# A change to a kernel

A Trainium2 kernel in Tile for eight cores. Each change is traced through the code before it is run; then its result is given, and at the end why.

## The inputs

From the reference program:

~~~python
kernel_name = 'mk_prb_d1_jaxref_r4_e89807'
_drawn_inputs = setup_float32
def setup_float32(seed: int=0):
    np.random.seed(seed)
    _w = jnp.asarray
    def _L0_attn_setup():
        import jax, jax.numpy as jnp
        import numpy as np
        B, T, D, H, R = (1, 1024, 256, 16, 64)
        HD = D // H
        STD = 0.02
        def _low_rank_proj(x, a, b):
            mid = jnp.einsum('btd,hdr->bhtr', x, a)
            return jnp.einsum('bhtr,hrd->bhtd', mid, b)
        key = jax.random.key(0)
        ks = jax.random.split(key, 8)
        return {'hidden_states': jax.random.normal(ks[0], (B, T, D), jnp.float32), 'q_a': STD * jax.random.normal(ks[1], (H, D, R), jnp.float32), 'q_b': STD * jax.random.normal(ks[2], (H, R, HD), jnp.float32), 'k_a': STD * jax.random.normal(ks[3], (H, D, R), jnp.float32), 'k_b': STD * jax.random.normal(ks[4], (H, R, HD), jnp.float32), 'v_w': STD * jax.random.normal(ks[5], (D, D), jnp.float32), 'v_b': jnp.zeros((D,), jnp.float32), 'o_w': STD * jax.random.normal(ks[6], (D, D), jnp.float32), 'o_b': jnp.zeros((D,), jnp.float32)}
    _L0_attn_in = _L0_attn_setup()
    def _L0_ffn_setup():
        import jax, jax.numpy as jnp
        import numpy as np
        N_EXPERT_CAPACITY = 2
        key = jax.random.key(0)
        k1, k2, k3, k4 = jax.random.split(key, 4)
        B, S, D, E, F = (8, 256, 256, 8, 512)
        x = jax.random.normal(k1, (B, S, D), dtype=jnp.float32)
        choice_w = jax.random.uniform(k2, (E, D), dtype=jnp.float32, minval=-1.0, maxval=1.0) * (1.0 / np.sqrt(D))
        w1 = jax.random.uniform(k3, (E, D, F), dtype=jnp.float32, minval=-1.0, maxval=1.0) * (1.0 / np.sqrt(D))
        w2 = jax.random.uniform(k4, (E, F, D), dtype=jnp.float32, minval=-1.0, maxval=1.0) * (1.0 / np.sqrt(F))
        return {'x': x, 'choice_w': choice_w, 'w1': w1, 'w2': w2}
    _L0_ffn_in = _L0_ffn_setup()
    _d = {'L0_attn_hidden_states': _L0_attn_in['hidden_states'], 'L0_attn_q_a': _L0_attn_in['q_a'], 'L0_attn_q_b': _L0_attn_in['q_b'], 'L0_attn_k_a': _L0_attn_in['k_a'], 'L0_attn_k_b': _L0_attn_in['k_b'], 'L0_attn_v_w': _L0_attn_in['v_w'], 'L0_attn_v_b': _L0_attn_in['v_b'], 'L0_attn_o_w': _L0_attn_in['o_w'], 'L0_attn_o_b': _L0_attn_in['o_b'], 'L0_ffn_choice_w': _L0_ffn_in['choice_w'], 'L0_ffn_w1': _L0_ffn_in['w1'], 'L0_ffn_w2': _L0_ffn_in['w2']}
    _x0 = _d['L0_attn_hidden_states']
    _d['L0_attn_hidden_states'] = jax.random.normal(jax.random.fold_in(jax.random.key(0), 1), (16, 512, 256), dtype=_x0.dtype)
    del _x0
    return _d
def setup_float32(seed=0):
    import zlib
    import numpy as np
    out = dict(_drawn_inputs(seed))
    spreads = {'L0_attn_v_b': (0.0, 0.292), 'L0_attn_o_b': (0.0, 0.1)}
    factors = {'L0_attn_q_a': 8.0,
     'L0_attn_q_b': 8.0,
     'L0_attn_k_a': 8.0,
     'L0_attn_k_b': 8.0,
     'L0_attn_v_w': 4.8}
    for name, (base, spread) in spreads.items():
        noise = np.random.default_rng([zlib.crc32(name.encode()), seed]).standard_normal(out[name].shape)
        drawn = base * np.exp(spread * noise) if base else spread * noise
        out[name] = jnp.asarray(drawn.astype(out[name].dtype))
    for name, factor in factors.items():
        out[name] = (out[name] * factor).astype(out[name].dtype)
    return out
def setup_inputs():
    return {k: jnp.asarray(v).astype(jnp.bfloat16) for k, v in setup_float32(0).items()}
~~~

## The kernel

This version passes the check below.

~~~python
from concourse.libnrt import PhysicalAddress
from concourse.replica_groups import get_dma_mask_from_physical, logical_to_physical_core_id
from contextlib import ExitStack
from itertools import chain
import concourse.bass as bass
import concourse.tile as tile
from concourse import mybir
from concourse.masks import make_identity
F32 = mybir.dt.float32
BF = mybir.dt.bfloat16
I32 = mybir.dt.int32
U16 = mybir.dt.uint16
ACT = mybir.ActivationFunctionType
ALU = mybir.AluOpType
AX = mybir.AxisListType
CORES = ("core_a", "core_b", "hbm")
SHIFT = 26.0
def input_shard_spec():
    return {"L0_attn_hidden_states": (CORES, None, None)}
def kernel(tc, ins, outs):
    nc = tc.nc
    V, A, G, PE, SY = nc.vector, nc.scalar, nc.gpsimd, nc.tensor, nc.sync
    x = ins["L0_attn_hidden_states"]
    out = outs[0]
    NB = 2
    with (
        tc.sbuf_pool(name="cst", bufs=1) as cst,
        tc.sbuf_pool(name="wrk", bufs=2) as wrk,
        tc.sbuf_pool(name="ptp", bufs=12) as ptp,
        tc.psum_pool(name="psc", bufs=2) as psc,
        tc.psum_pool(name="psm", bufs=2) as psm,
        tc.psum_pool(name="psy", bufs=1) as psy,
        tc.tile_pool(name="drm", bufs=1, space=bass.MemoryType.DRAM) as drm,
    ):
        def sb(shape, dt, name):
            return cst.tile(shape, dt, name=name)
        early_cm = tc.sbuf_pool(name="early", bufs=1)
        early = early_cm.__enter__()
        def eb(shape, dt, name):
            return early.tile(shape, dt, name=name)
        def mps(shape, dt, name="mps"):
            return psm.tile(shape, dt, name=name, tag="mps")
        epst = sb([128, 1], F32, "epst")
        V.memset(epst[:], 1e-5)
        warm = sb([128, 1], F32, "warm")
        A.activation(warm[:], epst[:], ACT.Sqrt)
        x_sb = sb([128, 8, 256], BF, "x_sb")
        aT = {(nm, g): eb([128, 1, 1024], BF, f"aT{nm}{g}") for nm in "kq" for g in range(2)}
        def load_aT(q, nm, g):
            src = ins[f"L0_attn_{nm}_a"][:, :, :].flatten().rearrange("(m c) -> m c", c=128)
            q.dma_start_transpose(out=aT[nm, g][:], in_=src[1024 * g : 1024 * g + 1024, :])
        def load_b(q, nm, t_, g):
            src = ins[f"L0_attn_{nm}_b"][:, :, :].rearrange("h r e -> r h e")
            for hh in range(2):
                q.dma_start(out=t_[64 * hh : 64 * hh + 64, 8 * g : 8 * g + 8, hh], in_=src[:, 8 * g : 8 * g + 8])
        qb = eb([128, 16, 2, 16], BF, "qb")
        kb = eb([128, 16, 2, 16], BF, "kb")
        G.memset(kb[:], 0.0)
        G.memset(qb[:], 0.0)
        vw = eb([128, 2, 256], BF, "vw")
        owT = sb([128, 2, 256], BF, "owT")
        cw = eb([8, 256], BF, "cw")
        vb = sb([128, 2], BF, "vb")
        ob = sb([128, 256], BF, "ob")
        w1 = sb([128, 8, 2, 512], BF, "w1")
        w2 = sb([128, 8, 4, 256], BF, "w2")
        xv = x[:, :, :].rearrange("b (t p) d -> p (b t) d", p=128)
        SY.dma_start(out=x_sb[:, 0:2], in_=xv[:, 0:2])
        SY.dma_start(out=x_sb[:, 2:4], in_=xv[:, 2:4])
        load_aT(SY, "k", 0)
        load_aT(SY, "q", 0)
        load_b(A, "k", kb, 0)
        load_b(A, "q", qb, 0)
        SY.dma_start(out=x_sb[:, 4:8], in_=xv[:, 4:8])
        SY.dma_start(out=cw[:], in_=ins["L0_ffn_choice_w"][:, :])
        SY.dma_start(out=vw[:], in_=ins["L0_attn_v_w"][:, :].rearrange("(a p) i -> p a i", p=128))
        xT = eb([128, 2, 1024], BF, "xT")
        for b in range(NB):
            SY.dma_start_transpose(out=xT[:, :, 512 * b : 512 * b + 512], in_=x[b])
        load_b(SY, "k", kb, 1)
        load_aT(SY, "k", 1)
        load_b(SY, "q", qb, 1)
        load_aT(SY, "q", 1)
        SY.dma_start_transpose(out=owT[:], in_=ins["L0_attn_o_w"][:, :])
        with nc.allow_non_contiguous_dma(reason="512-byte bias vector"):
            SY.dma_start(out=vb[:], in_=ins["L0_attn_v_b"][:].rearrange("(a p) -> p a", p=128))
        SY.dma_start(out=ob[:], in_=ins["L0_attn_o_b"][:].partition_broadcast(128))
        for e in range(8):
            SY.dma_start(out=w1[:, e], in_=ins["L0_ffn_w1"][e].rearrange("(p h) f -> p h f", h=2))
        SY.dma_start(out=w2[:, 0:4], in_=ins["L0_ffn_w2"][0:4].rearrange("e (a p) d -> p e a d", p=128))
        SY.dma_start(out=w2[:, 4:8], in_=ins["L0_ffn_w2"][4:8].rearrange("e (a p) d -> p e a d", p=128))
        ip_i = sb([128, 1], I32, "ip_i")
        G.iota(ip_i[:], pattern=[[0, 1]], base=0, channel_multiplier=1)
        f_i = eb([128, 32], I32, "f_i")
        G.iota(f_i[:], pattern=[[1, 32]], base=0, channel_multiplier=0)
        wz = eb([128, 512], BF, "wz")
        V.memset(wz[:], 0.0)
        ident = sb([128, 128], BF, "ident")
        make_identity(nc, ident[:])
        tmp_i3 = sb([128, 1], I32, "tmp_i3")
        head4 = sb([128, 1], F32, "head4")
        mask4 = sb([128, 4], F32, "mask4")
        shb = sb([128, 1], F32, "shb")
        G.memset(shb[:], -SHIFT)
        mhalf = sb([128, 1], F32, "mhalf")
        G.memset(mhalf[:], -0.5)
        vpad = sb([128, NB * 4, 16, 32], BF, "vpad")
        identf = sb([128, 128], F32, "identf")
        make_identity(nc, identf[:])
        ones = sb([128, 128], BF, "ones")
        G.memset(ones[:], 1.0)
        oneh = sb([128, 2, 32], BF, "oneh")
        G.memset(oneh[:], 0.0)
        se_i = eb([128, 8], I32, "se_i")
        G.iota(se_i[:], pattern=[[-16, 8]], base=0, channel_multiplier=1)
        sel = sb([128, 8], BF, "sel")
        selp = sb([128, 2, 8], BF, "selp")
        G.memset(selp[:], 0.0)
        oddr = sb([128, 512], U16, "oddr")
        odd_i = sb([128, 1], I32, "odd_i")
        iota_p = sb([128, 1], F32, "iota_p")
        tmp_i2 = sb([128, 1], I32, "tmp_i2")
        c1 = sb([128, 1], F32, "c1")
        same8 = eb([128, 32], F32, "same8")
        NIT = 8
        cstep = sb([128, NIT], F32, "cstep")
        row_i = eb([128, 128, 8], I32, "row_i")
        iotaE = sb([128, 128, 8], BF, "iotaE")
        bd_i = eb([128, 128], I32, "bd_i")
        G.iota(bd_i[:], pattern=[[1, 128]], base=128, channel_multiplier=-1)
        rep16 = sb([128, 128], BF, "rep16")
        cc_i = eb([128, 8], I32, "cc_i")
        G.iota(cc_i[:], pattern=[[1, 8]], base=0, channel_multiplier=0)
        s4 = eb([128, 2], I32, "s4")
        s4f = eb([128, 2], F32, "s4f")
        maskc = sb([128, 8], F32, "maskc")
        gt = sb([128, 8, 16, 2], BF, "gt")
        G.memset(gt[:], 0.0)
        tk_i = eb([128, 4], I32, "tk_i")
        G.iota(tk_i[:], pattern=[[128, 4]], base=-256, channel_multiplier=1)
        q8 = eb([128, 1], I32, "q8")
        q8f = eb([128, 1], F32, "q8f")
        st = sb([128, 8, 6], F32, "st")
        mv = sb([128, 8, 2], F32, "mv")
        rstd = sb([128, 8], F32, "rstd")
        xn = sb([128, 8, 256], BF, "xn")
        va = sb([128, 8], F32, "va")
        sq = sb([128, 8], F32, "sq")
        def stats(t0, n):
            for i in range(t0, t0 + n):
                V.bn_stats(st[:, i], x_sb[:, i])
                if i > t0:
                    V.bn_aggr(mv[:, i - 1], st[:, i - 1])
            V.bn_aggr(mv[:, t0 + n - 1], st[:, t0 + n - 1])
        def norm(i):
            V.tensor_scalar(xn[:, i], x_sb[:, i], mv[:, i, 0:1], rstd[:, i : i + 1], ALU.subtract, ALU.mult)
        def dsl(ap2, H):
            return ap2.rearrange("p (m h) -> p h m", h=2)[:, H]
        xnT = sb([128, 2, 1024], BF, "xnT")
        WT = {}
        def w_fold(nm, g, tag, eng, wp=None):
            b_ = kb if nm == "k" else qb
            split = wp is not None
            if not split:
                wp = psy.tile([128, 8, 2, 16], F32, name="wp", tag=tag)
            for h in range(8):
                PE.matmul(
                    wp[:, h],
                    lhsT=aT[nm, g][:, 0, 128 * h : 128 * h + 128],
                    rhs=b_[:, 8 * g + h],
                    start=True, stop=True,
                )
            if not split:
                w_out(nm, g, eng, wp)
        def w_out(nm, g, eng, wp):
            w_ = sb([128, 2, 8, 16], BF, f"W{nm}{g}")
            src = wp[:].rearrange("p h a e -> p a h e")
            if eng is A:
                A.copy(w_[:], src)
            else:
                V.tensor_copy(w_[:], src)
            for H in range(2):
                WT[nm, g, H] = w_[:, H].rearrange("p h e -> p (h e)")
        qT = sb([128, 2, 1024], BF, "qT")
        kM = sb([128, 4, 2, 1024], BF, "kM")
        MORD = (0, 2, 1, 3)
        vT = sb([128, 2, 256], BF, "vT")
        def lps(shape, dt):
            return psy.tile(shape, dt, name="lps", tag="L")
        cwT = sb([128, 2, 8], BF, "cwT")
        sew = sb([128, 8], F32, "sew")
        lg = eb([128, 8, 8], F32, "lg")
        t1 = eb([128, 8, 8], F32, "t1")
        m8 = sb([128, 8], F32, "m8")
        s8 = sb([128, 8], F32, "s8")
        prob = eb([128, 8, 8], F32, "prob")
        prep = eb([128, 4, 16, 8], F32, "prep")
        VV = eb([128, 512], F32, "VV")
        lo = sb([128, 1], F32, "lo")
        thr = sb([128, 1], F32, "thr")
        cnt = sb([128, 1], F32, "cnt")
        cnt32 = eb([128, 32], F32, "cnt32")
        junk32 = eb([128, 32], F32, "junk32")
        npz = sb([128, 1], F32, "npz")
        junk = eb([128, 512], BF, "junk")
        msk = eb([128, 512], F32, "msk")
        cum = eb([128, 512], F32, "cum")
        zer = eb([128, 512], BF, "zer")
        pos = eb([128, 512], BF, "pos")
        posT = sb([128, 4, 16], BF, "posT")
        posd = drm.tile([128, 512], BF, name="posd")
        rl = sb([128, 4, 32], BF, "rl")
        yT = sb([128, 2, NB, 512], BF, "yT")
        pts = {}
        Ls = {}
        us = {}
        late_cm = tc.sbuf_pool(name="late", bufs=1, reuse_waits="tile")
        def lb(shape, dt, name):
            return late.tile(shape, dt, name=name)
        units = [(b, g, qd, kind) for g in range(2) for b in range(NB) for kind in range(5) for qd in range(2)]
        def score(i):
            b, g, qd, kind = units[i]
            u = psc.tile([128, 2, 512], F32, name="u", tag="sc")
            pt = ptp.tile([128, 2, 512], BF, name="pt")
            us[i] = u, pt
            if kind < 2:
                items = [(0, kind, 0)]
            elif kind < 4:
                items = [(0, kind - 2, 1), (384, kind - 2, 3)]
            else:
                items = [(0, 0, 2), (256, 1, 2)]
            for c0, par, j in items:
                n = 512 - 128 * j
                for bank in range(2):
                    r = qd + 2 * bank
                    rows = slice(64 * bank, 64 * bank + 64)
                    PE.matmul(
                        u[:, bank, c0 : c0 + n],
                        lhsT=kM[rows, 2 * qd + par, g, 512 * b + 128 * j : 512 * b + 128 * j + 128],
                        rhs=qT[rows, g, 512 * b + 128 * j : 512 * b + 512],
                        start=True, stop=True, skip_group_check=True,
                    )
                    pts[b, g, r, par, j] = (pt, bank, c0)
        DVE_MASKED = range(33, 40)
        tri = sb([128, 128], BF, "tri")
        def expo(i):
            u, pt = us.pop(i)
            kind = units[i][3]
            A.activation(pt[:], u[:], ACT.Exp, bias=shb[:], scale=0.25)
            if kind < 2:
                aps = [(pt[:, :, 0:128], [[0, 2], [1, 128]])]
            elif kind < 4:
                aps = [(pt[:, :, 0:128], [[0, 2], [1, 128]]), (pt[:, :, 384:512], [[0, 2], [1, 128]])]
            else:
                blk = pt[:].rearrange("p a (c t) -> p a c t", c=2)[:, :, :, 0:128]
                aps = [(blk, [[0, 2], [0, 2], [1, 128]])]
            if i in DVE_MASKED:
                return [blk for blk, _ in aps]
            for blk, pat in aps:
                G.affine_select(out=blk, in_=blk, pattern=pat, compare_op=ALU.is_ge, fill=0.0, base=0, channel_multiplier=-1)
        def av(b, g, ev=A.copy):
            Y = psy.tile([128, 512], F32, name="Y", tag="Y")
            L = psy.tile([128, 512], F32, name="L", tag="L")
            for jps in (((0, 0),), ((0, 1),), ((1, 0), (3, 0)), ((1, 1), (3, 1)), ((2, 0), (2, 1))):
                for j, par in jps:
                    n = 512 - 128 * j
                    for dst, lhs in ((L, oneh[:, par]), (Y, None)):
                        for r in range(4):
                            pt, bank, c0 = pts[b, g, r, par, j]
                            PE.matmul(
                                dst[32 * r : 32 * r + 32, 128 * j : 512],
                                lhsT=vpad[:, b * 4 + j, g * 8 + 2 * r + par] if lhs is None else lhs,
                                rhs=pt[:, bank, c0 : c0 + n],
                                start=(j == 0 and par == 0), stop=(j == 2 and par == 1), skip_group_check=True,
                            )
                yield
            Ls = wrk.tile([128, 512], BF, name="Ya0", bufs=3)
            ev(Ls[:], L[:])
            Ys = wrk.tile([128, 512], BF, name="Ya1", bufs=3)
            V.tensor_copy(Ys[:], Y[:])
            yield
            ltp = mps([128, 4, 8], F32)
            for t in range(4):
                PE.matmul(ltp[:, t], lhsT=Ls[:, 128 * t : 128 * t + 128], rhs=sel[:], start=True, stop=True)
            rr = rl[:, 2 * b + g]
            with nc.allow_low_precision(reason="a factor of bf16 data"):
                V.reciprocal(rr, ltp[:].rearrange("p t c -> p (t c)"))
            rlb = wrk.tile([128, 4, 128], BF, name="rlb")
            V.tensor_copy(rlb[:].rearrange("p t (c e) -> p (t c) e", e=16), rr[:, :, None].to_broadcast([128, 32, 16]))
            yield
            R = mps([128, 512], F32)
            for t in range(4):
                PE.matmul(R[:, 128 * t : 128 * t + 128], lhsT=rlb[:, t], rhs=ident[:], start=True, stop=True)
            V.tensor_tensor(yT[:, g, b], Ys[:], R[:], ALU.mult)
            yield
        def av_joint(b, g, ev=A.copy):
            Y = {}
            for jps in (((0, 0),), ((0, 1),), ((1, 0), (3, 0)), ((1, 1), (3, 1)), ((2, 0), (2, 1))):
                for j, par in jps:
                    if j == 0:
                        Y[par] = psy.tile([128, 512], F32, name="Y", tag="YL"[par])
                    for r in range(4):
                        pt, bank, c0 = pts[b, g, r, par, j]
                        n = 512 - 128 * j
                        PE.matmul(
                            Y[par][32 * r : 32 * r + 32, 128 * j : 512],
                            lhsT=vpad[:, b * 4 + j, g * 8 + 2 * r + par],
                            rhs=pt[:, bank, c0 : c0 + n],
                            start=(j == 0), stop=(j == 2), skip_group_check=True,
                        )
                yield
            Ya = [wrk.tile([128, 512], BF, name=f"Ya{par}", bufs=3) for par in range(2)]
            ev(Ya[0][:], Y[0][:])
            V.tensor_copy(Ya[1][:], Y[1][:])
            yield
            ltp = mps([128, 4, 8], F32)
            for t in range(4):
                for par in range(2):
                    PE.matmul(ltp[:, t], lhsT=Ya[par][:, 128 * t : 128 * t + 128], rhs=selp[:, par], start=(par == 0), stop=(par == 1))
            rr = rl[:, 2 * b + g]
            with nc.allow_low_precision(reason="a factor of bf16 data"):
                V.reciprocal(rr, ltp[:].rearrange("p t c -> p (t c)"))
            rlb = wrk.tile([128, 4, 8, 16], BF, name="rlb")
            V.tensor_copy(rlb[:].rearrange("p t c e -> p (t c) e"), rr[:, :, None].to_broadcast([128, 32, 16]))
            yu = Ya[0]
            if b == 0:
                V.copy_predicated(yu[:], oddr[:], Ya[1][:])
            yield
            R = mps([128, 512], F32)
            for t in range(4):
                PE.matmul(R[:, 128 * t : 128 * t + 128], lhsT=rlb[:, t].rearrange("p c e -> p (c e)"), rhs=ident[:], start=True, stop=True)
            if b:
                V.copy_predicated(yu[:], oddr[:], Ya[1][:])
            V.tensor_tensor(yT[:, g, b], yu[:], R[:], ALU.mult)
            yield
        def g_w(nm):
            wp = mps([128, 8, 2, 16], F32)
            w_fold(nm, 1, None, V, wp)
            yield
            w_out(nm, 1, V, wp)
            yield
        def g_proj_v(b):
            for s2 in range(2):
                pp = mps([128, 2, 256], F32)
                for s in range(2):
                    t = b * 4 + s2 * 2 + s
                    for H in range(2):
                        PE.matmul(pp[:, s], lhsT=xnT[:, H, 128 * t : 128 * t + 128], rhs=vT[:, H], start=(H == 0), stop=(H == 1))
                t0 = b * 4 + s2 * 2
                src = pp[:].rearrange("p s (hp par e) -> p (s hp) par e", par=2, e=16)
                dst = vpad[:, t0 : t0 + 2].rearrange("p s (hp par) w -> p (s hp) (par w)", par=2)
                yield
                V.tensor_copy(dst.rearrange("p x (c e) -> p x c e", c=4)[:, :, 0::3], src)
                yield
        def g_proj_qk(b, g, ev=A.copy):
            sl = slice(512 * b, 512 * b + 512)
            pp = {}
            for nm in ("k", "q"):
                pp[nm] = mps([128, 512], F32)
                for H in range(2):
                    PE.matmul(pp[nm][:], lhsT=WT[nm, g, H], rhs=xnT[:, H, sl], start=(H == 0), stop=(H == 1))
                if nm == "k":
                    yield
            kt = wrk.tile([128, 512], BF, name="kt")
            ev(kt[:], pp["k"][:])
            for m in (1, 3):
                G.tensor_tensor(kM[:, m, g, sl], kt[:], mask4[:, m : m + 1].to_broadcast([128, 512]), ALU.mult)
            yield
            V.tensor_copy(qT[:, g, sl], pp["q"][:])
            yield
            for m in (0, 2):
                V.tensor_scalar(kM[:, m, g, sl], kt[:], mask4[:, m : m + 1], None, ALU.mult)
            yield
        def g_xnT1():
            tp = mps([128, 2, 512], BF)
            for i in range(4):
                for H in range(2):
                    PE.transpose(tp[:, H, 128 * i : 128 * i + 128], dsl(xn[:, 4 + i], H), ident[:])
                if i % 2:
                    yield
            V.tensor_copy(xnT[:, :, 512:1024], tp[:])
        def g_search():
            vps = lps([128, 512], F32)
            for t in range(4):
                PE.transpose(vps[:, 128 * t : 128 * t + 128], prep[:, t].rearrange("p r k -> p (r k)"), identf[:])
            yield
            V.tensor_copy(VV[:], vps[:])
            yield
            for it in range(NIT):
                V.tensor_scalar(junk[:], VV[:], thr[:] if it else cstep[:, 0:1], None, ALU.is_ge, ALU.add, accum_out=cnt[:])
                yield
                V.transpose(cnt32[:], cnt[:].to_broadcast([128, 32]))
                yield
                V.scalar_tensor_tensor(junk32[:], cnt32[:], 127.5, same8[:], ALU.is_ge, ALU.mult, accum_out=npz[:])
                yield
                V.scalar_tensor_tensor(lo[:], npz[:], 9.0 ** -(it + 1), lo[:], ALU.mult, ALU.add)
                if it < NIT - 1:
                    V.tensor_tensor(thr[:], cstep[:, it + 1 : it + 2], lo[:], ALU.add)
                    yield
            V.tensor_scalar(msk[:], VV[:], lo[:], None, ALU.is_ge)
            yield
            V.tensor_tensor_scan(cum[:], msk[:], zer[:], 0.0, ALU.add, ALU.add)
            yield
            V.tensor_tensor(pos[:], cum[:], msk[:], ALU.mult)
            SY.dma_start(out=posd[:], in_=pos[:])
            yield
            ptps = mps([128, 4, 128], BF)
            for t in range(4):
                PE.transpose(ptps[:, t], pos[:, 128 * t : 128 * t + 128], ident[:])
            V.tensor_copy(posT[:], ptps[:].rearrange("p t (r k) -> p t r k", k=8)[:, :, :, 0])
            yield
        gsb = sb([128, 16], F32, "gsb")
        hTs = {}
        ohT = sb([128, 16, 512], BF, "ohT")
        def g_dispatch(b):
            oh = ohs[b]
            for t in range(4):
                V.tensor_tensor(oh[:, t], iotaE[:], posT[:, t, None, b * 8 : b * 8 + 8].to_broadcast([128, 128, 8]), ALU.is_equal)
                yield
            gp = mps([128, 2, 128], F32)
            for eh in range(2):
                for t in range(4):
                    for e4 in range(4):
                        PE.matmul(
                            gp[32 * e4 : 32 * e4 + 32, eh],
                            lhsT=gt[:, b * 4 + t].rearrange("p e k -> p (e k)"), rhs=oh[:, t, :, 4 * eh + e4],
                            start=(t == 0), stop=(t == 3), skip_group_check=True,
                        )
            gr = wrk.tile([128, 2, 128], BF, name="gr")
            V.tensor_copy(gr[:], gp[:])
            yield
            gq = mps([128, 2, 128], BF)
            for eh in range(2):
                PE.transpose(gq[:, eh], gr[:, eh], ident[:])
            flat = gq[:].rearrange("p h c -> p (h c)")
            pick = lambda k: bass.AP(tensor=flat.tensor, offset=flat.offset + k, ap=[flat.ap[0], [136, 2], [34, 4]])
            tc8 = wrk.tile([128, 8, 8], BF, name="tc8")
            V.tensor_tensor(
                tc8[:].rearrange("p (h e) c -> p h e c", h=2),
                pick(1)[:, :, :, None].to_broadcast([128, 2, 4, 8]),
                maskc[:, None, None, :].to_broadcast([128, 2, 4, 8]), ALU.mult,
            )
            V.tensor_copy(gsb[:, b * 8 : b * 8 + 8].rearrange("p (h e) -> p h e", h=2), pick(0))
            yield
            ip = mps([128, 64], F32)
            PE.matmul(ip[:], lhsT=rep16[:], rhs=tc8[:].rearrange("p e c -> p (e c)"), start=True, stop=True)
            idx = wrk.tile([128, 64], U16, name="idx")
            yield
            V.tensor_scalar(idx[:], ip[:], 256.0, 2.0, ALU.add, ALU.mult)
            for q in range(2):
                G.indirect_copy(
                    xin[:, b, 4 * q : 4 * q + 4].rearrange("p e s h -> p (e s) h"),
                    xnI[:, b],
                    idx[:, 32 * q : 32 * q + 32],
                    True,
                )
                yield
        def g_h(e):
            hT = late.tile([128, 4, 256], BF, name=f"hT{e}")
            if e in (2, 5):
                hps = [psy.tile([128, 2, 256], F32, name="hp", tag=tag) for tag in "LY"]
            else:
                hp = psc.tile([128, 4, 256], F32, name="hp", tag="sc")
                hps = [hp[:, 0:2], hp[:, 2:4]]
            for f in range(4):
                for H in range(2):
                    PE.matmul(hps[f // 2][:, f % 2], lhsT=w1[:, e, H, 128 * f : 128 * f + 128], rhs=xin[:, :, e, :, H], start=(H == 0), stop=(H == 1))
            yield
            if e in (2, 5):
                for i in range(2):
                    A.activation(hT[:, 2 * i : 2 * i + 2], hps[i][:], ACT.Silu)
            else:
                A.activation(hT[:], hp[:], ACT.Silu)
            hTs[e] = hT
        bias = sb([128, 256], F32, "bias")
        xb = sb([128, 8, 256], F32, "xb")
        def g_bias():
            vbb = wrk.tile([128, 2, 128], BF, name="vbb", bufs=1)
            V.tensor_copy(vbb[:], vb[:, :, None].to_broadcast([128, 2, 128]))
            yield
            bps = mps([128, 256], F32)
            for gi in range(2):
                PE.matmul(bps[:], lhsT=vbb[:, gi], rhs=owT[:, gi], start=(gi == 0), stop=(gi == 1))
            V.tensor_tensor(bias[:], bps[:], ob[:], ALU.add)
            yield
        def g_ohT():
            def bc(c):
                t_ = wrk.tile([128, 4, 512], BF, name="posbc")
                SY.dma_start(out=t_[:], in_=posd[:].rearrange("(r k) t -> r k t", k=8)[4 * c : 4 * c + 4, 0].partition_broadcast(128))
                return t_
            nxt = [bc(0), bc(1)]
            yield
            for c in range(4):
                cur = nxt.pop(0)
                for i in range(4):
                    V.tensor_scalar(ohT[:, 4 * c + i], cur[:, i], iota_p[:], None, ALU.is_equal)
                    if i == 1:
                        yield
                if c < 2:
                    nxt.append(bc(c + 2))
                yield
        flag = sb([1, 1], I32, "flag")
        okc = sb([128, 1], BF, "okc")
        cmask = sb([128, 896], BF, "cmask")
        def g_flag():
            rlv = rl[:].rearrange("p a c -> p (a c)")
            ok = wrk.tile([128, 128], BF, name="ok", bufs=1)
            V.tensor_scalar(ok[:], rlv, 1e-32, None, ALU.is_ge)
            V.scalar_tensor_tensor(ok[:], rlv, 1e30, ok[:], ALU.is_le, ALU.mult, accum_out=okc[:])
            yield
            fp = mps([1, 1], F32)
            PE.matmul(fp[:], lhsT=okc[:], rhs=ones[:, 0:1], start=True, stop=True)
            V.tensor_scalar(flag[:], fp[:], 16384.0, None, ALU.not_equal)
            yield
        def guard():
            bad = nc.values_load(flag[:], min_val=0, max_val=1)
            with tc.If(bad != 0):
                vz = ohs[0].rearrange("p t s e -> p (t s e)").rearrange("p (t e s) -> p t e s", t=4, e=8)
                V.memset(vz, 0.0)
                hm = wrk.tile([128, 2], F32, name="hm", bufs=1)
                V.tensor_scalar(hm[:, 0:1], iota_p[:], 64.5, None, ALU.is_lt)
                V.tensor_scalar(hm[:, 1:2], iota_p[:], 64.5, None, ALU.is_gt)
                with tc.For_i(0, NB) as b, tc.For_i(0, 2) as g:
                    for c in range(8):
                        V.tensor_copy(
                            vz[:, :, c, 16 * c : 16 * c + 16],
                            vpad[:, bass.ds(4 * b, 4), bass.ds(8 * g + c, 1), 16 * (c % 2) : 16 * (c % 2) + 16].rearrange("p t o e -> p (t o) e"),
                        )
                    with tc.For_i(0, 4) as t:
                        exact(vz, hm, b, g, t)
        def exact(vz, hm, b, g, t):
            Yx = psy.tile([128, 128], F32, name="Yx", tag="Y")
            qh = wrk.tile([128, 2, 128], BF, name="qh", bufs=1)
            for u in range(2):
                V.tensor_scalar(
                    qh[:, u], qT[:, bass.ds(g, 1), bass.ds(512 * b + 128 * t, 128)].rearrange("p o t -> p (o t)"),
                    hm[:, u : u + 1], None, ALU.mult,
                )
            for c in range(8):
                S = psy.tile([128, 512], F32, name="S", tag="L")
                PE.matmul(
                    S[:],
                    lhsT=qh[:, c // 4],
                    rhs=kM[:, c % 4, bass.ds(g, 1), bass.ds(512 * b, 512)].rearrange("p o t -> p (o t)"),
                    start=True, stop=True,
                )
                V.tensor_tensor(S[:], S[:], cmask[:, bass.ds(384 - 128 * t, 512)], ALU.add)
                mx = wrk.tile([128, 3], F32, name="mx")
                V.tensor_reduce(mx[:, 0:1], S[:], AX.X, ALU.max)
                V.tensor_scalar(mx[:, 0:1], mx[:, 0:1], -0.25, None, ALU.mult)
                P = ptp.tile([128, 512], F32, name="P", tag="pt")
                A.activation(P[:], S[:], ACT.Exp, bias=mx[:, 0:1], scale=0.25, accum_out=mx[:, 1:2])
                V.reciprocal(mx[:, 2:3], mx[:, 1:2])
                Pn = ptp.tile([128, 512], BF, name="Pn", tag="pt")
                V.tensor_scalar(Pn[:], P[:], mx[:, 2:3], None, ALU.mult)
                tp = mps([128, 512], BF)
                for j in range(4):
                    PE.transpose(tp[:, 128 * j : 128 * j + 128], Pn[:, 128 * j : 128 * j + 128], ident[:])
                PT = ptp.tile([128, 512], BF, name="PT", tag="pt")
                V.tensor_copy(PT[:], tp[:])
                for j in range(4):
                    PE.matmul(Yx[:], lhsT=vz[:, j, c], rhs=PT[:, 128 * j : 128 * j + 128], start=(c == 0 and j == 0), stop=(c == 7 and j == 3))
            V.tensor_copy(yT[:, bass.ds(g, 1), bass.ds(b, 1), bass.ds(128 * t, 128)].rearrange("p o u t -> p (o u t)"), Yx[:])
        xnI = sb([128, 2, 512, 2], BF, "xnI")
        order = tc.manual_schedule(
            engines={mybir.EngineType.PE, mybir.EngineType.Activation, mybir.EngineType.DVE, mybir.EngineType.Pool}
        )
        order.__enter__()
        G.iota(row_i[:], pattern=[[1, 128], [0, 8]], base=1, channel_multiplier=0)
        vp2 = vpad[:].rearrange("p t (h par) w -> p (t h) (par w)", par=2)
        vp4 = vpad[:].rearrange("p t (g h par) w -> p t g h (par w)", g=2, par=2)
        G.tensor_copy(iotaE[:], row_i[:])
        G.memset(cmask[:], 0.0)
        G.affine_select(out=cmask[:], in_=cmask[:], pattern=[[-1, 896]], compare_op=ALU.is_ge, fill=-3e38, base=384, channel_multiplier=1)
        G.memset(zer[:], 0.0)
        V.tensor_scalar(tmp_i3[:], ip_i[:], 4, 3, ALU.logical_shift_right, ALU.bitwise_and)
        V.tensor_scalar(tmp_i2[:], ip_i[:], 7, None, ALU.bitwise_and)
        V.tensor_scalar(q8[:], ip_i[:], 31, 3, ALU.bitwise_and, ALU.logical_shift_right)
        V.tensor_scalar(f_i[:], f_i[:], 3, None, ALU.logical_shift_right)
        V.tensor_copy(head4[:], tmp_i3[:])
        V.tensor_scalar(c1[:], tmp_i2[:], 1.0, None, ALU.add)
        V.tensor_copy(q8f[:], q8[:])
        for m in range(4):
            V.tensor_scalar(mask4[:, m : m + 1], head4[:], float(m), None, ALU.is_equal)
        V.tensor_scalar(same8[:], f_i[:], q8f[:], None, ALU.is_equal)
        for i in range(NIT):
            G.tensor_scalar(cstep[:, i : i + 1], c1[:], 9.0 ** -(i + 1), None, ALU.mult)
        dm = psc.tile([128, 2, 512], F32, name="dm", tag="sc")
        def warmup(n):
            for i in range(n):
                PE.matmul(dm[:, i % 2], lhsT=wz[:, 0:128], rhs=wz[:], start=True, stop=True, skip_group_check=True)
        warmup(10)
        stats(0, 4)
        A.activation(sq[:, 0:4], mv[:, 0:4, 1], ACT.Sqrt, bias=epst[:])
        A.activation(warm[:], shb[:], ACT.Exp)
        V.tensor_scalar(sel[:], se_i[:], 0.0, None, ALU.is_equal)
        V.tensor_scalar(odd_i[:], ip_i[:], 16, None, ALU.bitwise_and)
        for par in range(2):
            V.tensor_scalar(selp[:, par, par::2], se_i[:, par::2], 16.0 - 32.0 * par, None, ALU.is_equal)
        V.tensor_scalar(iota_p[:], ip_i[:], 1.0, None, ALU.add)
        V.tensor_scalar(s4[:, 0:1], ip_i[:], 4, None, ALU.logical_shift_right)
        V.reciprocal(rstd[:, 0:4], sq[:, 0:4])
        w_fold("k", 0, "Y", A)
        V.tensor_copy(s4f[:, 0:1], s4[:, 0:1])
        for i in range(4):
            norm(i)
        V.tensor_scalar(bd_i[:], bd_i[:], 15, None, ALU.bitwise_and)
        V.tensor_scalar(maskc[:], cc_i[:], s4f[:, 0:1], None, ALU.is_equal)
        V.tensor_scalar(rep16[:], bd_i[:], 0.0, None, ALU.is_equal)
        warmup(2)
        tp = mps([128, 2, 512], BF)
        for i in range(4):
            for H in range(2):
                PE.transpose(tp[:, H, 128 * i : 128 * i + 128], dsl(xn[:, i], H), ident[:])
        w_fold("q", 0, "L", A)
        for H in range(2):
            V.tensor_copy(xnT[:, H, 0:512], tp[:, H])
        stats(4, 2)
        pp = {nm: mps([128, 512], F32) for nm in "kq"}
        for nm in "kq":
            for H in range(2):
                PE.matmul(pp[nm][:], lhsT=WT[nm, 0, H], rhs=xnT[:, H, 0:512], start=(H == 0), stop=(H == 1))
        kt = wrk.tile([128, 512], BF, name="kt")
        A.copy(kt[:], pp["k"][:])
        A.copy(qT[:, 0, 0:512], pp["q"][:])
        for m in MORD:
            V.tensor_scalar(kM[:, m, 0, 0:512], kt[:], mask4[:, m : m + 1], None, ALU.mult)
        stats(6, 2)
        V.tensor_scalar(sq[:, 4:8], mv[:, 4:8, 1], 1e-5, None, ALU.add)
        G.tensor_tensor(rstd[:, 4:8], sq[:, 4:8], mhalf[:].to_broadcast([128, 4]), ALU.pow)
        for g in range(2):
            G.memset(vp4[:, :, g, :, 16:48], 1.0 - g)
        for par in range(2):
            G.memset(oneh[:, par, 16 * par : 16 * par + 16], 1.0)
        wd = psy.tile([128, 512], F32, name="wd", tag="Y")
        def warm_pe(n):
            for _ in range(n):
                PE.matmul(wd[:], lhsT=wz[:, 0:128], rhs=wz[:], start=True, stop=True, skip_group_check=True)
        score(0)
        expo(0)
        tpc = lps([128, 2, 8], BF)
        for c in range(2):
            PE.transpose(tpc[:, c], cw[:, 128 * c : 128 * c + 128], ident[0:8, 0:8])
        score(1)
        expo(1)
        V.tensor_copy(cwT[:], tpc[:])
        tpv = mps([128, 4, 128], BF)
        for H in range(2):
            for a in range(2):
                PE.transpose(tpv[:, H * 2 + a], dsl(vw[:, a], H), ident[:])
        warm_pe(1)
        score(2)
        rp = lps([128, 9, 8], F32)
        for c in range(2):
            PE.matmul(rp[:, 8], lhsT=ones[:], rhs=cwT[:, c], start=(c == 0), stop=(c == 1))
        for i in range(8):
            for c in range(2):
                PE.matmul(rp[:, i], lhsT=xT[:, c, 128 * i : 128 * i + 128], rhs=cwT[:, c], start=(c == 0), stop=(c == 1))
        warm_pe(1)
        V.tensor_copy(vT[:].rearrange("p h (a o) -> p (h a) o", a=2), tpv[:])
        V.tensor_copy(sew[:], rp[:, 8])
        norm(4)
        V.tensor_tensor(t1[:], mv[:, :, 0:1].to_broadcast([128, 8, 8]), sew[:, None, :].to_broadcast([128, 8, 8]), ALU.mult)
        norm(5)
        V.tensor_tensor(lg[:], rp[:, 0:8], t1[:], ALU.subtract)
        V.tensor_copy(gt[:, :, 0:8, 1].rearrange("p (b t) e -> p b t e", b=2), tk_i[:, None, :, None].to_broadcast([128, 2, 4, 8]))
        V.tensor_tensor(lg[:], lg[:], rstd[:, :, None].to_broadcast([128, 8, 8]), ALU.mult)
        V.tensor_reduce(m8[:], lg[:], AX.X, ALU.max)
        V.tensor_tensor(lg[:], lg[:], m8[:, :, None].to_broadcast([128, 8, 8]), ALU.subtract)
        norm(6)
        norm(7)
        expo(2)
        pv0, pv1, x1, routed, wk, wq = g_proj_v(0), g_proj_v(1), g_xnT1(), g_search(), g_w("k"), g_w("q")
        qk10, qk01, qk11 = g_proj_qk(1, 0), g_proj_qk(0, 1), g_proj_qk(1, 1, V.tensor_copy)
        av00, av10, av01, av11 = av_joint(0, 0), av_joint(1, 0), av(0, 1), av(1, 1)
        d0, d1, bi, oT = g_dispatch(0), g_dispatch(1), g_bias(), g_ohT()
        def mass():
            V.memset(lo[:], 0.0)
            V.tensor_reduce(s8[:], lg[:], AX.X, ALU.add)
            V.reciprocal(s8[:], s8[:])
            V.tensor_tensor(prob[:], lg[:], s8[:, :, None].to_broadcast([128, 8, 8]), ALU.mult)
            pv = prob[:].rearrange("p (b t) e -> p t b e", b=2)
            for t in range(4):
                V.tensor_copy(prep[:, t].rearrange("p (b e) k -> p b e k", b=2), pv[:, t][:, :, :, None].to_broadcast([128, 2, 8, 8]))
            V.tensor_copy(gt[:, :, 0:8, 0], prob[:])
            yield
        ms = mass()
        hs = chain(*[g_h(e) for e in range(8)])
        plan = {
            2: [pv0],
            3: ["lg", x1, pv0, ms],
            4: [x1, x1, pv0],
            5: [routed, pv0, routed, qk10],
            6: [qk10, qk10, routed],
            7: [routed, qk10, routed, routed, routed],
            8: [av00, routed, wk],
            9: [wk, routed, routed, routed, av00, pv1, "x0"],
            10: [wq, wq, pv1, routed],
            11: [routed, av00, routed, routed, "x1"],
            12: [av00, pv1, routed],
            13: [routed, pv1, qk01, routed, routed],
            14: [av00, qk01, routed],
            15: [av00, qk01, routed, routed, routed],
            16: [qk01, av10, routed],
            17: [routed, qk11, routed, routed],
            18: [av10, qk11, routed],
            19: [qk11, routed, routed, routed],
            20: [av10, qk11, routed, bi],
            21: [routed, routed, routed, routed, "wm"],
            22: ["wm", av10],
            23: ["wm"],
            24: ["wm", av10],
            25: [av10, routed, "late", d0],
            26: [d0, d0, d0],
            27: [av01, d1, oT],
            28: [av01, d0, d1],
            29: [d0, d1, d1],
            30: [av01, d0],
            31: [d0, d1, oT],
            32: [av01, d1, d0, oT],
            33: [av01, d1, oT],
            34: [d1, av01, oT],
            35: [d1, av01, av11],
            36: [av11, av01, bi],
            37: [av10],
            38: [av11],
            39: [hs, av11],
        }
        score(3)
        blks = None
        def mask_by_product(blks):
            for blk in blks or ():
                m_ = tri[:, None, :] if len(blk.shape) == 3 else tri[:, None, None, :]
                V.tensor_tensor(blk, blk, m_.to_broadcast(list(blk.shape)), ALU.mult)
        for i in range(2, 40):
            if i > 2:
                score(i + 1) if i + 1 < 40 else None
                due = blks
                blks = expo(i)
                mask_by_product(due)
            for step in plan[i]:
                if step == "lg":
                    A.activation(lg[:], lg[:], ACT.Exp)
                elif step in ("x0", "x1"):
                    b = int(step[1])
                    if b:
                        G.memset(tri[:], 1.0)
                        G.affine_select(out=tri[:], in_=tri[:], pattern=[[1, 128]], compare_op=ALU.is_ge, fill=0.0, base=0, channel_multiplier=-1)
                        G.tensor_copy(oddr[:], odd_i[:].to_broadcast([128, 512]))
                    G.tensor_copy(xnI[:, b], xnT[:, :, 512 * b : 512 * b + 512].rearrange("p h t -> p t h"))
                elif step == "wm":
                    wm = mps([128, 512], F32)
                    for _ in range(2):
                        PE.matmul(wm[:], lhsT=wz[:, 0:128], rhs=wz[:], start=True, stop=True, skip_group_check=True)
                elif step == "late":
                    early_cm.__exit__(None, None, None)
                    late = late_cm.__enter__()
                    xin = lb([128, 2, 8, 128, 2], BF, "xin")
                    y = lb([128, 8, 2, 256], BF, "y")
                    ohs = [lb([128, 4, 128, 8], BF, "oh")[:], y[:].rearrange("p e b d -> p (e b d)").rearrange("p (t s e) -> p t s e", t=4, e=8)]
                else:
                    next(step, None)
        for i in range(8):
            G.tensor_tensor(xb[:, i], x_sb[:, i], bias[:], ALU.add)
        mask_by_product(blks)
        for gen in (routed, qk11, d0, d1, av01, bi):
            for _ in gen:
                pass
        flagged = g_flag()
        for steps in ([av11, av10], [av11, av00], [av11, av00], [av11, flagged], [flagged]):
            for step in steps:
                next(step, None)
            next(hs, None)
        for gen in (av11, av00, av10, flagged, hs):
            for _ in gen:
                pass
        for _ in oT:
            pass
        guard()
        order.__exit__(None, None, None)
        every = [w1[:, 2 * i : 2 * i + 2].rearrange("p e h f -> p (e h f)").rearrange("p (r d) -> p r d", r=8) for i in range(4)]
        every += [t_.rearrange("p g t -> p (g t)").rearrange("p (r d) -> p r d", r=8) for t_ in (qT[:], kM[:, 0], kM[:, 1], kM[:, 2])]
        mine = [lb([128, 256], BF, f"mine{i}") for i in range(8)]
        outv = out[:, :, :].rearrange("(r b) (t p) d -> b t p r d", b=2, p=128)
        with tc.collective(replica_groups=[list(range(8))], shared_outs=[w1[:], qT[:], kM[:]], sems=8) as cc:
            def expert_out(b):
                for eh in range(2):
                    yp = psc.tile([128, 4, 256], F32, name="yp", tag="sc")
                    for e4 in range(4):
                        e = eh * 4 + e4
                        for f in range(4):
                            PE.matmul(yp[:, e4], lhsT=hTs[e][:, f, 128 * b : 128 * b + 128], rhs=w2[:, e, f], start=(f == 0), stop=(f == 3))
                    for e4 in range(4):
                        e = eh * 4 + e4
                        A.activation(y[:, e, b], yp[:, e4], ACT.Copy, scale=gsb[:, b * 8 + e : b * 8 + e + 1])
            def combine(i):
                b, t = divmod(i, 4)
                op = mps([128, 256], F32) if t % 2 else psy.tile([128, 256], F32, name="op", tag="YL"[t // 2])
                for g in range(2):
                    PE.matmul(op[:], lhsT=yT[:, g, b, 128 * t : 128 * t + 128], rhs=owT[:, g], start=(g == 0), stop=False)
                for e in range(8):
                    PE.matmul(op[:], lhsT=ohT[:, b * 8 + e, 128 * t : 128 * t + 128], rhs=y[:, e, b], start=False, stop=(e == 7))
                V.tensor_tensor(mine[i][:], op[:], xb[:, i], ALU.add)
            expert_out(0)
            for i in range(3):
                combine(i)
            expert_out(1)
            for i in range(3, 8):
                combine(i)
            for arm in tc.SwitchCoreId([mybir.EngineType.Pool, mybir.EngineType.SP], n=128):
                rank = arm.logical % 8
                node = arm.pa.node_id
                root = PhysicalAddress.from_phys(logical_to_physical_core_id(arm.logical - rank, node), node_id=node)
                for i in range(8):
                    cc.remote_dma(
                        every[i][:, rank], mine[i][:], remote_sem=cc.sems[i], pid=root.pnc, routing_id=root.rid,
                        dma_engine_mask=get_dma_mask_from_physical(int(arm), root.phys),
                    )
                if rank == 0:
                    for i in range(8):
                        n = 0
                        for r in range(8):
                            src = logical_to_physical_core_id(arm.logical + r, node)
                            n += get_dma_mask_from_physical(src, root.phys).bit_count()
                        cc.wait_inc(cc.sems[i], n, acquire=[every[i]])
                        SY.dma_start(out=outv[i // 4, i % 4], in_=every[i])
        late_cm.__exit__(None, None, None)
~~~

## The check

Each version is built for the chip and then run in the instruction-level simulator with its race detector on. The run must end, and the outputs must be finite and agree with the reference within bounds. A version can fail by a data race, a semaphore race, a deadlock, NaN or inf, wrong values, a read of memory that it has not written, or a refusal by the build. The simulator fills memory that was never written with NaN and refuses most reads of bytes that still belong to an earlier tile. Tile gives a tile its slot at its first write; tiles of one tag take their slots in the order in which the code first writes them, while other ready work may be reordered; a deadlock over slots is found when the kernel is built.

## Change 1, to the kernel above

~~~diff
--- before.py
+++ after.py
@@ -680,6 +680,7 @@
             V.reciprocal(s8[:], s8[:])
             V.tensor_tensor(prob[:], lg[:], s8[:, :, None].to_broadcast([128, 8, 8]), ALU.mult)
             pv = prob[:].rearrange("p (b t) e -> p t b e", b=2)
+            yield
             for t in range(4):
                 V.tensor_copy(prep[:, t].rearrange("p (b e) k -> p b e k", b=2), pv[:, t][:, :, :, None].to_broadcast([128, 2, 8, 8]))
             V.tensor_copy(gt[:, :, 0:8, 0], prob[:])
@@ -688,12 +689,12 @@
         hs = chain(*[g_h(e) for e in range(8)])
         plan = {
             2: [pv0],
-            3: ["lg", x1, pv0, ms],
-            4: [x1, x1, pv0],
-            5: [routed, pv0, routed, qk10],
-            6: [qk10, qk10, routed],
-            7: [routed, qk10, routed, routed, routed],
-            8: [av00, routed, wk],
+            3: ["lg", x1, ms],
+            4: [x1, x1, ms],
+            5: [pv0, routed, qk10, routed],
+            6: [qk10, routed],
+            7: [qk10, pv0, routed, routed, routed, routed, qk10],
+            8: [pv0, av00, routed, wk],
             9: [wk, routed, routed, routed, av00, pv1, "x0"],
             10: [wq, wq, pv1, routed],
             11: [routed, av00, routed, routed, "x1"],
~~~

### Trace

1. The diff, hunk by hunk.
- `mass()`: a `yield` after `pv = prob[:]...`. The body now takes two `next` calls: first `lo`, `s8`, `prob`; then `prep` and `gt[:, :, 0:8, 0]`.
- `plan[3]`, `plan[4]`: `pv0` leaves both, and `ms` is now in both. `x1` keeps one call in 3 and two in 4.
- `plan[5]`: order becomes `pv0, routed, qk10, routed`.
- `plan[6]`: one `qk10` instead of two.
- `plan[7]`: `qk10, pv0, routed×4, qk10`.
- `plan[8]`: `pv0` put in front of `av00`.
Touched: PSUM tag `mps` (2 slots), tag `L`, `prep`, `gt`, `vpad`, `qT`, `kM`, `kt`. No new tile, shape or operand.

2. Is `mass` driven far enough? `ms` appears in 3 and in 4, so two calls, which reach the last `yield`. All its statements run. The first reader of `prep` is the first `routed` call, `PE.transpose(vps[:, ...], prep[:, t]...)`, now in `plan[5]`, traced after 4. Call 2 in `plan[4]` writes `prep[:, t]` for t = 0..3, every element (2×8×8 per t). The reader of `gt` is `g_dispatch`, first in 25. `lo` is cleared in call 1, in 3, while its first update is `scalar_tensor_tensor(lo...)` in `routed`, at 7. All written before read.

3. Does `mass` still see the exponentials? `plan[3]` is `["lg", x1, ms]`; `A.activation(lg[:], lg[:], ACT.Exp)` precedes `V.tensor_reduce(s8[:], lg[:], ...)` in the trace. The two are on different engines, and Tile adds the wait for the read after write. `prob` is written on Vector in call 1 and read on Vector in call 2. The automatic DRAIN after each Vector op does not make a same-engine read-after-write safe, by the Trainium skill's VectorE page, but Tile tracks the dependency and emits the semaphore. Intact.

4. How many `pv0` calls are there? `g_proj_v(0)` yields four times: matmuls s2=0, copy, matmuls s2=1, copy. Old: 2, 3, 4, 5. New: 2, 5, 7, 8. Four again. Call 2 (5) writes `vpad` t 0 and 1; call 4 (8) writes t 2 and 3. `av00` starts in 8 directly after `pv0`. Its first item is j=0, reading `vpad[:, 0, ...]`; j=1 and 3 come at its third call, in 11. Both are after the copies, so values are complete when read.

5. Is `xnT` ready for `pv0` and `qk10`? `pv0` reads `xnT[:, H, 0:512]`, written in the prologue. `qk10` reads columns 512:1024, written by the tail of `g_xnT1`. That generator yields after i=1 and i=3, so calls 1 in 3, 2 and 3 in 4; the third runs `V.tensor_copy(xnT[:, :, 512:1024], tp[:])`. `qk10` starts in 5, after that. Order kept.

6. Slots of `mps`: does any first write wait on a release that comes later on the same engines? Under `manual_schedule`, PE, Activation, DVE and Pool keep code order. The sequence is:
- prologue `tp`, `pp["k"]`, `pp["q"]`, `tpv`: each has its copy traced before the loop.
- 2: `pv0` tile P1 written. 3: `x1` tile X written. Both slots taken: P1 until 5, X until 4.
- 4: X copied; no new `mps` tile is asked for. `ms` allocates none.
- 5: `pv0` copies P1 out first; then `routed` call 1 uses `lps`, tag `L`; then `qk10` call 1 writes K.
- 6: `qk10` call 2 writes Q, and `ev` (A.copy) releases K.
- 7: `qk10` call 3 copies Q to `qT`; `pv0` call 3 writes P2; at most one other is still live.
- 8: `pv0` copies P2; `wk` call 1 writes its fold.
The third tile in this run, K, is preceded by the readers of both P1 and X. Q needs a slot while K may still occupy one: the other is free, since P1 and X are both read out. P2 needs K's or Q's slot: K is released by the A.copy in 6, Q by the V copy traced just before. The fold in 8 follows both. So there is never a third live tile, whether slots rotate or come from a free list.

7. Cross-engine cycle? For K on PE to start it needs the V copy of X in 4; the V copy of P1 in 5 needs only PE matmuls from 2. V's earlier work in 4 (`x1` copy, `prep` copies) needs PE transposes of 3 and 4, and Activation's Exp of `lg` in 3. Activation's Exp comes after `expo(3)`, whose `u` was written by `score(3)` before the loop. `score(4)` to `score(8)` need `sc` slots, released by `expo` calls on Activation that wait on no V work of this stretch except the earlier setup. A.copy of K in 6 follows `expo(6)` and K's matmuls. Every wait points back in the trace, so no cycle forms.

8. Does score 10 find its data? `units[10]` is b=1, g=0, kind 0, qd 0. `score(i + 1)` at i=9 reads `kM[rows, 0, 0, 512:640]` and `qT[rows, 0, 512:1024]`. `qk10` calls: 5, 6, 7, 7. Call 2 in 6 writes m=1, 3 on Pool, call 3 `qT`, call 4 `kM` m=0, 2 at the end of 7. All four precede 9, with a whole trip between.

9. `kt`, `bufs=2`: the prologue's and `qk10`'s are the two live ones; `qk01` asks for the next at 14, after `qk10`'s last read in 7. Is its Pool reader also done by then? Tile's release depends on all accessors, so the wait covers it.

10. `routed`: old counts 2, 1, 4, 1 for 5 to 8; new 2, 1, 4, 1. So its position from 9 on is unchanged, and so is `posd`. Tag `L`: `vps` is first written in 5; its predecessor `rp` is read by the `lg` subtraction before the loop. `av00` call 2 in 9 takes `L`, after `VV` is copied in 5. Call 1 takes `Y` in 8, whose last user `wd` has no reader and finishes earlier on PE.

11. `pt` slots: 12, and `expo(12)` needs unit 0's, read last by `av00` call 1 in 8. `av00`'s calls kept their trips, so that pressure is as before. Bank conflicts: the pools' banks do not change, and two live tiles do not share one.

12. Weighing. The riskiest new access is P1 held from 2 to 5 beside X in the two-slot `mps`; the line that closes it is `5: [pv0, routed, qk10, routed]`, with P1's copy ahead of the next allocation, and X's copy in 4. The split of `mass` is closed by `ms` in both 3 and 4, ahead of `routed` in 5. No fault was found; the same arithmetic runs in another order, and the version is expected to pass.

Verdict before the run: it passes the check (chance of passing: 95 in 100).

### Result

The version passed the check.

## Why change 1 passed

A near version deadlocked:

~~~text
concourse.bass_interp.DeadlockException: Deadlock detected!
Tile posbc_1099 (needed by I-1100, InstDMACopy from kernel.py::489) is waiting for a slot of tag 'posbc' (without tag= or offset=, a tile's tag is its name) of pool 'wrk' (bufs=2); all of that tag's slots are held by posbc_928, posbc_930.
If the tiles on a line above must be live at the same time, raise bufs= for their tag or give some of them another tag.
Core 0, ins I-888, BassTilePoolBoundary (release boundary of pool early) from kernel.py::757 deadlocked waiting for instruction I-1288, InstMatmult from kernel.py::409 to complete in instruction I-888
[cut]
~~~

From that version to this one:

~~~diff
--- before.py
+++ after.py
@@ -692,8 +692,8 @@
             3: ["lg", x1, ms],
             4: [x1, x1, ms],
-            5: [routed, qk10, pv0, routed],
-            6: [routed, pv0, qk10],
-            7: [routed, qk10, routed, pv0, qk10, routed],
-            8: [av00, routed, wk],
+            5: [pv0, routed, qk10, routed],
+            6: [qk10, routed],
+            7: [qk10, pv0, routed, routed, routed, routed, qk10],
+            8: [pv0, av00, routed, wk],
             9: [wk, routed, routed, routed, av00, pv1, "x0"],
             10: [wq, wq, pv1, routed],
~~~

The fragile place is the `early` boundary in `plan[25]`: `[av10, routed, "late", d0]`. `pos` is an `early` tile, and its last reader is the final stage of `g_search`, `PE.transpose(ptps[:, t], pos[...])`.

Counting from the code, `routed` needs 37 `next` calls to reach that stage: 2 for `vps` and `VV`, 28 for `it` 0 to 6, 3 for `it` 7, then `msk`, `cum`, `pos`, `ptps`. The version gives 8 calls in `plan[5]` to `plan[8]` (2, 1, 4, 1) and 29 in 9 to 25. Call 37 is the `routed` directly before `"late"`.

The near version gives 2, 1, 3, 1. Its 37th call comes only in the drain loop after the plan, behind `d0` and `d1`. The message fits: the release boundary of pool `early`, I-888, waits for I-1288, an `InstMatmult` from line 409, which by the line numbers of the diffs and the message is `PE.transpose(ptps[:, t], ...)`. Under `manual_schedule` that instruction sits on PE behind the dispatch matmuls, which need `oh`, a `late` tile opened only after the boundary; the message is cut before it would print the wait of `oh`. The `posbc` line is likely downstream: the Vector reads that free its two slots queue behind writes of `oh`.

The line that prevents it is `7: [qk10, pv0, routed, routed, routed, routed, qk10]`. The deciding rule, that a pool's release waits for every accessor of its tiles, comes from the message and the language's release rule.

On a chip. No chip run of this version is shown, and a pass in the simulator leaves that open.

The trace in hindsight. Step 10 decided it: `routed` "old counts 2, 1, 4, 1 for 5 to 8; new 2, 1, 4, 1", so its position from 9 on is unchanged. Recounted, 8 calls stand in each. The step did not say why the count matters: no step adds up the 37 calls or looks at the `early` release in 25. Step 7's "Every wait points back in the trace" was tested only around trips 3 to 6. The result settles the point for slots and cycles in this kernel's build. Steps 2, 4, 6 and 8 hold when recounted; `pv0` falls in 2, 5, 7 and 8, `qk10` in 5, 6, 7 and 7.

To carry over. When calls of a generator are moved in a hand-written plan, count them up to each pool release: a stage that reads a tile of the released pool must not sit, on an ordered engine, behind work that needs a tile of the pool opened after it on its bytes, and one missing call can close a cycle.
